# A change to a kernel

A Trainium2 kernel in raw Bass. Each change is traced through the code before it is run; then its result is given, and at the end why.

## The inputs

The reference program's inputs, by name, type and shape:

~~~text
dense_ctx: float32 [512, 16]
ids: int32 [512, 39]
tbl_0: float32 [12500, 32]
tbl_1: float32 [125000, 32]
tbl_2: float32 [1000, 32]
tbl_3: float32 [12500, 32]
tbl_4: float32 [12500, 32]
tbl_5: float32 [125000, 32]
tbl_6: float32 [1000, 32]
tbl_7: float32 [1250, 32]
tbl_8: float32 [125000, 32]
tbl_9: float32 [1000, 32]
tbl_10: float32 [1250, 32]
tbl_11: float32 [125000, 32]
tbl_12: float32 [12500, 32]
tbl_13: float32 [125000, 32]
tbl_14: float32 [12500, 32]
tbl_15: float32 [1000, 32]
tbl_16: float32 [1250, 32]
tbl_17: float32 [125000, 32]
tbl_18: float32 [1000, 32]
tbl_19: float32 [12500, 32]
tbl_20: float32 [1250, 32]
tbl_21: float32 [12500, 32]
tbl_22: float32 [1250, 32]
tbl_23: float32 [1000, 32]
tbl_24: float32 [1000, 32]
tbl_25: float32 [1000, 32]
tbl_26: float32 [12500, 32]
tbl_27: float32 [1000, 32]
tbl_28: float32 [12500, 32]
tbl_29: float32 [12500, 32]
tbl_30: float32 [1000, 32]
tbl_31: float32 [1000, 32]
tbl_32: float32 [12500, 32]
tbl_33: float32 [1250, 32]
tbl_34: float32 [1250, 32]
tbl_35: float32 [12500, 32]
tbl_36: float32 [12500, 32]
tbl_37: float32 [1000, 32]
tbl_38: float32 [12500, 32]
W_top1: float32 [757, 512]
b_top1: float32 [512]
W_top2: float32 [512, 256]
b_top2: float32 [256]
W_top3: float32 [256, 1]
L0_rec_w: float32 [32, 741, 32]
~~~

## The kernel

This version passes the check below.

~~~python
from contextlib import ExitStack
import numpy as np
import concourse.bass as bass
from concourse import mybir
ALU = mybir.AluOpType
ACT = mybir.ActivationFunctionType
BF16 = mybir.dt.bfloat16
F16 = mybir.dt.float16
F32 = mybir.dt.float32
I32 = mybir.dt.int32
U16 = mybir.dt.uint16
U8 = mybir.dt.uint8
P = 128
F = 39
K = 32
B = 512
NCHUNK = B // P
G = P // K
NBLK = -(-F // G)
NDENSE = 16
H1, H2 = 512, 256
M1, M2 = H1 // P, H2 // P
TABLE_ROWS = [12500, 125000, 1000, 12500, 12500, 125000, 1000, 1250, 125000, 1000, 1250, 125000, 12500,
              125000, 12500, 1000, 1250, 125000, 1000, 12500, 1250, 12500, 1250, 1000, 1000, 1000, 12500,
              1000, 12500, 12500, 1000, 1000, 12500, 1250, 1250, 12500, 12500, 1000, 12500]
HP = 125
LOOKED = [0, 1, 2, 4]
GATHERED = [J for J in range(NBLK) if J not in LOOKED]
NHOT = len(LOOKED)
SMALL = [f for f in range(F) if TABLE_ROWS[f] == 1000] + [f for f in range(F) if TABLE_ROWS[f] == 1250]
HOT_FIELDS = [SMALL[G * h:G * h + G] for h in range(NHOT)]
NSLICE = [TABLE_ROWS[fields[0]] // HP for fields in HOT_FIELDS]
assert all(TABLE_ROWS[f] == HP * n for fields, n in zip(HOT_FIELDS, NSLICE) for f in fields)
SLICE_BASE = [sum(NSLICE[:h]) for h in range(NHOT)]
ROW_SETS = sorted(set(NSLICE))
HOT_BUFS = 6
_rest = [f for f in range(F) if not any(f in fields for fields in HOT_FIELDS)]
BLOCKS = []
for _J in range(NBLK):
    if _J in LOOKED:
        BLOCKS.append(HOT_FIELDS[LOOKED.index(_J)])
    else:
        BLOCKS.append(_rest[:G])
        _rest = _rest[G:]
assert not _rest
FIELDS_IN = [len(fields) for fields in BLOCKS]
DIAGONAL = [[(0, 1), (0, 2), (1, 3)], [(2, 1), (3, 0), (3, 2)]]
LAST_DIAGONAL = [(2, 0), (0, 1), (1, 2)]
QUADS = []
for _J in range(NBLK):
    QUADS += [(_J, _I, FIELDS_IN[_J]) for _I in range(_J)]
    QUADS.append((_J, _J, 2 if FIELDS_IN[_J] == G else 1))
NQUAD = len(QUADS)
TILE_BASE = [sum(n for _, _, n in QUADS[:q]) for q in range(NQUAD + 1)]
NTILE = TILE_BASE[-1]
FIRST_QUAD = [min(q for q in range(NQUAD) if QUADS[q][0] == J) for J in range(NBLK)]
LAST_QUAD = [max(q for q in range(NQUAD) if QUADS[q][0] == J) for J in range(NBLK)]
W_BASE = [sum(J + 1 for J in range(_J)) for _J in range(NBLK + 1)]
WTILES = W_BASE[NBLK]
TBANKS = 6
XTILES = 12
RUNS, RUN_BANK, RUN_SLOT = [], [], []
for _q in range(NQUAD):
    _n = 2 if FIELDS_IN[QUADS[_q][0]] == G else 3
    for _i in range(0, QUADS[_q][2], _n):
        _k = sum(FIELDS_IN[QUADS[_run[0]][0]] == FIELDS_IN[QUADS[_q][0]] for _run in RUNS)
        RUNS.append((_q, _i, min(_n, QUADS[_q][2] - _i)))
        RUN_BANK.append(_n * (_k % (TBANKS // _n)))
        RUN_SLOT.append(_n * (_k % (XTILES // _n)))
NRUN = len(RUNS)
RUN_OF_TILE = [p for p, (_, _, n) in enumerate(RUNS) for _ in range(n)]
FIRST_TILE = [TILE_BASE[q] + i for q, i, _ in RUNS]
def run_ahead(p, at):
    return max([i + 1 for i in range(p) if at[i] < at[p] + RUNS[p][2] and at[p] < at[i] + RUNS[i][2]], default=0)
ZTILES = P // G
ZM = ZTILES // G
NZ = -(-NTILE // ZTILES)
ROUNDS = [[0, 1], [2, 3], [4]]
SEL_LAG = 2
KEEP_LEAD = 3
PACE = 2
Z_LAG = 2
PAUSE = 256
def sources(q):
    J, I, n = QUADS[q]
    if I < J:
        return [[(r, c) for c in range(G)] for r in range(n)]
    if FIELDS_IN[J] == G:
        return DIAGONAL
    return [LAST_DIAGONAL]
def source_rows(q, i):
    J, I, n = QUADS[q]
    if I < J:
        return slice(K * i, K * i + K)
    return slice(P // n * i, P // n * i + P // n)
def w_tile(q):
    J, I, _ = QUADS[q]
    return W_BASE[J] + I
def pair_of(a, b):
    i, j = min(a, b), max(a, b)
    return i * (2 * F - i - 1) // 2 + (j - i - 1)
def z_row(t, r):
    return (t // ZTILES) * P + (t % G) * K + (t % ZTILES // G) * G + r
_taken = {(TILE_BASE[q] + i, c) for q in range(NQUAD) for i, tile in enumerate(sources(q)) for _, c in tile}
_free = [z_row(t, c) for t in range(NTILE) for c in range(G) if (t, c) not in _taken]
DENSE_ROWS = []
while len(DENSE_ROWS) < NDENSE // 2:
    _a, _b = _free[:2]
    if _a // P == _b // P:
        DENSE_ROWS.append((min(_a, _b), abs(_a - _b)))
    _free = _free[2 if _a // P == _b // P else 1:]
DENSE_BLOCKS = sorted({first // P for first, _ in DENSE_ROWS})
def plan():
    steps, done = [], 0
    early = [(m, n) for n in range(len(ROUNDS)) for m in range(M1)]
    since = 0
    def sums(upto, exact):
        nonlocal done
        end = TILE_BASE[upto + 1] if upto >= 0 else 0
        while done < end and (exact or end - done >= G - done % G):
            n = min(G - done % G, end - done)
            steps.append(("sums", done, n))
            done += n
            if done % ZTILES == 0 or done == NTILE:
                steps.append(("z", (done - 1) // ZTILES, sum(s[0] == "sums" for s in steps)))
    def there(zb):
        names = [s[:2] for s in steps]
        return ("z", zb) in names and sum(s[0] == "quad" for s in names[names.index(("z", zb)):]) > Z_LAG
    steps += [("ids", 0), ("lower", 0), ("ids", 1), ("hot", 0, 0, 8), ("look", 0, 0, 3), ("lower", 1), ("ids", 2),
              ("look", 0, 3, 8), ("keep", 0), ("lower", 2), ("ids", 3), ("hot", 1, 0, 8), ("look", 1, 0, 8),
              ("lower", 3), ("keep", 1), ("hot", 2, 0, 8), ("look", 2, 0, 8), ("keep", 2), ("hot", 3, 0, 4),
              ("quad", 0), ("look", 3, 0, 2), ("hot", 3, 4, 6), ("quad", 1), ("look", 3, 2, 4), ("hot", 3, 6, 8),
              ("quad", 2), ("look", 3, 4, 6), ("hot", 3, 8, 10), ("quad", 3), ("look", 3, 6, 10), ("keep", 4),
              ("keep", 3)]
    sums(1, True)
    for q in range(4, NQUAD):
        J = QUADS[q][0]
        steps.append(("quad", q))
        since += 1
        for T in GATHERED[1:]:
            if q == FIRST_QUAD[T] - KEEP_LEAD:
                steps.append(("keep", T))
        near = any(0 < FIRST_QUAD[T] - KEEP_LEAD - q <= 1 for T in GATHERED)
        if early and since >= PACE and not near and all(there(zb) for zb in ROUNDS[early[0][1]]):
            steps.append(("early", *early.pop(0)))
            since = 0
        sums(q - SEL_LAG, False)
        sums(q - SEL_LAG - 1, True)
    sums(NQUAD - 2, True)
    steps += [("early", *e) for e in early]
    sums(NQUAD - 1, True)
    return steps
PLAN = plan()
TURNS = [s[1] for s in PLAN if s[0] == "keep"]
SUMS = [s for s in PLAN if s[0] == "sums"]
EARLY = [s[1:] for s in PLAN if s[0] == "early"]
SUMS_THROUGH = [next(i + 1 for i, s in enumerate(SUMS) if s[1] + s[2] >= FIRST_TILE[p] + RUNS[p][2])
                for p in range(NRUN)]
assert sorted(TURNS) == list(range(NBLK))
assert [T for T in TURNS if T in LOOKED] == LOOKED and [T for T in TURNS if T in GATHERED] == GATHERED
def turns(J):
    return TURNS.index(J) + 1
def lay_out_weights(w, W_top1):
    wst = np.zeros((G, K, WTILES, G, K), w.dtype)
    w1 = np.zeros((NZ * P, H1), W_top1.dtype)
    for q, (J, I, n) in enumerate(QUADS):
        for i, tile in enumerate(sources(q)):
            for src, c in tile:
                a, b = BLOCKS[J][src], BLOCKS[I][c]
                block = w[:, pair_of(a, b), :]
                wst[src, :, w_tile(q), c, :] = block if a > b else block.T
                w1[z_row(TILE_BASE[q] + i, c)] = W_top1[pair_of(a, b)]
    for i, (first, step) in enumerate(DENSE_ROWS):
        w1[first:first + step + 1:step] = W_top1[F * (F - 1) // 2 + 2 * i:][:2]
    return wst.reshape(P, WTILES * P), w1
def dlrm_tower(nc, tables, hot_tables, ids, hot_ids, dense_t, wst, w1, w2, columns, y):
    with ExitStack() as ctx:
        def sb(name, shape, dt=F32):
            return ctx.enter_context(nc.sbuf_tensor(name, shape, dt))
        def sem(name):
            return ctx.enter_context(nc.semaphore(name))
        ids_sb = sb("ids_sb", [P, NCHUNK * F], I32)
        ident = sb("ident", [P, P])
        sel = sb("sel", [P, ZM, K])
        gathered = {J: sb(f"gathered{J}", [P, NCHUNK, P]) for J in GATHERED}
        eT = sb("eT", [P, NBLK, B])
        w_sb = sb("w_sb", [P, WTILES, P])
        prod = sb("prod", [P, XTILES, B])
        row_int = {n: sb(f"row_int{n}", [P, n], I32) for n in ROW_SETS}
        row_of = {n: sb(f"row_of{n}", [P, n]) for n in ROW_SETS}
        hot_ids_sb = sb("hot_ids_sb", [NHOT * G, B], I32)
        ids16 = sb("ids16", [NHOT * G, B], F16)
        spread = sb("spread", [NHOT * G, NHOT * G, HP], F16)
        ids_half = [sb(f"ids_half{h}", [P, G, B], F16) for h in range(NHOT)]
        tabs = sb("tabs", [P, G * K * sum(NSLICE)])
        tab = [tabs[:, G * K * SLICE_BASE[h]:G * K * (SLICE_BASE[h] + NSLICE[h])].rearrange("p (f c) -> p f c", f=G)
               for h in range(NHOT)]
        upper = [tab[h].bitcast(BF16) for h in range(NHOT)]
        bytes_of = [tab[h].bitcast(U8) for h in range(NHOT)]
        lower = [[sb(f"lower{i}_{h}", [P, G, NSLICE[h] * K], BF16) for h in range(NHOT)] for i in range(2)]
        hot = [sb(f"hot{i}", [P, G, B], BF16) for i in range(HOT_BUFS)]
        columns_sb = sb("columns_sb", [P, M1 + 2 * M2])
        b1_sb = columns_sb[:, 0:M1]
        b2_sb = columns_sb[:, M1:M1 + M2]
        w3_sb = columns_sb[:, M1 + M2:]
        w1_sb = sb("w1_sb", [P, NZ, H1])
        w2_sb = sb("w2_sb", [P, M1, H2])
        z_sb = sb("z_sb", [P, NZ, B])
        pause = sb("pause", [P, PAUSE])
        h_early = [tabs[:, M1 * B * i:M1 * B * (i + 1)].rearrange("p (m b) -> p m b", m=M1) for i in range(2)]
        h1_sum = [prod[:, m, :] for m in range(M1)]
        h1_sb = [prod[:, M1 + m, :] for m in range(M1)]
        h2_sb = [prod[:, 2 * M1 + m, :] for m in range(M2)]
        y_sb = prod[0:1, 2 * M1 + M2, :]
        ps = ctx.enter_context(nc.psum_tensor("ps", [P, 8, B], F32))
        z_ps, side_ps = ps[:, 6, :], ps[:, 7, :]
        look_ps = [[ps[:, bank, :] for bank in banks] for banks in [(0, 1), (2, 3), (0, 1), (6, 7)]]
        ids_ps = [ps[0:HP, bank:bank + G, :] for bank in (0, 4, 4, 4)]
        h1_ps = [ps[:, bank, :] for bank in (1, 5, 2, 3)]
        h2_ps = [ps[:, bank, :] for bank in (0, 4)]
        y_ps = z_ps[0:1, :]
        ids_in = sem("ids_in")
        hot_ids_in = sem("hot_ids_in")
        tab_in = [sem(f"tab_in{h}") for h in range(NHOT)]
        w_in = [sem(f"w_in{J}") for J in range(NBLK)]
        mlp_in = sem("mlp_in")
        consts_zero = sem("consts_zero")
        consts_made = sem("consts_made")
        pad_zeroed = sem("pad_zeroed")
        rows_numbered = sem("rows_numbered")
        rows_made = sem("rows_made")
        ids16_made = sem("ids16_made")
        spread_made = sem("spread_made")
        ids_spread = sem("ids_spread")
        ids_half_made = sem("ids_half_made")
        lower_made = sem("lower_made")
        hot_made = sem("hot_made")
        hot_used = sem("hot_used")
        rows_in = {J: sem(f"rows_in{J}") for J in GATHERED}
        paused = sem("paused")
        turned = sem("turned")
        eT_made = sem("eT_made")
        t_made = sem("t_made")
        multiplied = sem("multiplied")
        summed = sem("summed")
        z_kept = sem("z_kept")
        dense_in = {zb: sem(f"dense_in{zb}") for zb in DENSE_BLOCKS}
        early_made = sem("early_made")
        early_kept = sem("early_kept")
        early_added = sem("early_added")
        h1_made = sem("h1_made")
        h1_added = sem("h1_added")
        h1_kept = sem("h1_kept")
        h2_made = sem("h2_made")
        h2_kept = sem("h2_kept")
        y_made = sem("y_made")
        y_kept = sem("y_kept")
        y_out = sem("y_out")
        mlp_loads = [(w1_sb[:, :, :], w1.rearrange("(k p) n -> p k n", p=P)),
                     (w2_sb[:, :, :], w2.rearrange("(k p) n -> p k n", p=P)),
                     (columns_sb[:, :], columns)]
        tab_pieces = [(0, 112), (112, HP)]
        hot_block = [(h, c) for h in range(NHOT) for c in range(NSLICE[h])]
        def wait_z(engine, zb):
            engine.wait_ge(z_kept, zb + 1)
            if zb in DENSE_BLOCKS:
                engine.wait_ge(dense_in[zb], 16 * sum(first // P == zb for first, _ in DENSE_ROWS))
        block = ctx.enter_context(nc.Block())
        @block.sync
        def _(sp):
            def load_table(h):
                for a, b in tab_pieces:
                    sp.dma_start(tab[h][a:b, :, :].rearrange("p f c -> p (f c)"),
                                 hot_tables[h][a:b, :]).then_inc(tab_in[h], 16)
            def load_w(J):
                a, b = W_BASE[J], W_BASE[J + 1]
                sp.dma_start(w_sb[:, a:b, :].rearrange("p t c -> p (t c)"),
                             wst[:, P * a:P * b]).then_inc(w_in[J], 16)
            sp.dma_start(ids_sb[:, :], ids).then_inc(ids_in, 16)
            sp.dma_start(hot_ids_sb[:, :], hot_ids).then_inc(hot_ids_in, 16)
            load_table(0)
            load_table(1)
            load_table(2)
            for J in range(3):
                load_w(J)
            load_table(3)
            for J in range(3, NBLK):
                load_w(J)
            for dst, src in mlp_loads:
                sp.dma_start(dst, src).then_inc(mlp_in, 16)
            for step in PLAN:
                if step[0] == "z" and step[1] in DENSE_BLOCKS:
                    sp.wait_ge(z_kept, step[1] + 1)
                    for i, (first, row_step) in enumerate(DENSE_ROWS):
                        if first // P == step[1]:
                            p = first % P
                            sp.dma_start(z_sb[p:p + row_step + 1:row_step, step[1], :],
                                         dense_t[2 * i:2 * i + 2, :]).then_inc(dense_in[step[1]], 16)
            sp.wait_ge(y_kept, 1)
            sp.dma_start(y.rearrange("b o -> o b"), y_sb).then_inc(y_out, 16)
            sp.wait_ge(y_out, 16)
        @block.gpsimd
        def _(pool):
            pool.memset(ident[:, :], 0.0).then_inc(consts_zero, 1)
            pool.memset(sel[:, :, :], 1.0).then_inc(consts_zero, 1)
            for n in ROW_SETS:
                pool.iota(row_int[n][:, :], pattern=[[1, n]], base=0, channel_multiplier=n).then_inc(rows_numbered, 1)
            pool.wait_ge(consts_zero, 2)
            pool.affine_select(out=ident[:, :], in_=ident[:, :], compare_op=ALU.not_equal, fill=1.0, base=0,
                               pattern=[[-1, P]], channel_multiplier=1).then_inc(consts_made, 1)
            pool.affine_select(out=sel[:, :, :], in_=sel[:, :, :], compare_op=ALU.is_ge, fill=0.0, base=0,
                               pattern=[[P, ZM], [-K, K]], channel_multiplier=1).then_inc(consts_made, 1)
            pool.wait_ge(consts_made, 2)
            pool.affine_select(out=sel[:, :, :], in_=sel[:, :, :], compare_op=ALU.is_ge, fill=0.0, base=K - 1,
                               pattern=[[-P, ZM], [K, K]], channel_multiplier=-1).then_inc(consts_made, 1)
            pool.wait_ge(ids_in, 16)
            fields = [(J, r) for J in GATHERED for r in range(FIELDS_IN[J])]
            pauses = 0
            for J, r in fields:
                f = BLOCKS[J][r]
                for b in range(NCHUNK):
                    pool.indirect_dma_start(
                        gathered[J][:, b, K * r:K * r + K], None, tables[f],
                        bass.IndirectOffsetOnAxis(ap=ids_sb[:, F * b + f:F * b + f + 1], axis=0),
                    ).then_inc(rows_in[J], 16)
                    if pauses:
                        pool.wait_ge(paused, pauses)
                    if (J, r, b) != (*fields[-1], NCHUNK - 1):
                        pool.memset(pause[:, :], 0.0).then_inc(paused, 1)
                        pauses += 1
            for i, (m, n) in enumerate(EARLY):
                if n > 0:
                    pool.wait_ge(early_kept, i + 1)
                    if n > 1:
                        pool.wait_ge(early_added, i - 2 * M1 + 1)
                    pool.tensor_tensor(h_early[0][:, m, :], h_early[0][:, m, :], h_early[1][:, m, :],
                                       ALU.add).then_inc(early_added, 1)
        @block.scalar
        def _(act):
            act.wait_ge(hot_ids_in, 16)
            act.activation(ids16[:, :], hot_ids_sb[:, :], ACT.Copy).then_inc(ids16_made, 1)
            act.wait_ge(rows_numbered, len(ROW_SETS))
            for n in ROW_SETS:
                act.activation(row_of[n][:, :], row_int[n][:, :], ACT.Copy).then_inc(rows_made, 1)
            for step in PLAN:
                if step[0] == "ids":
                    h = step[1]
                    act.wait_ge(ids_spread, h + 1)
                    act.activation(ids_half[h][0:HP, :, :], ids_ps[h], ACT.Copy).then_inc(ids_half_made, 1)
                elif step[0] == "lower":
                    h = step[1]
                    act.wait_ge(tab_in[h], 16 * len(tab_pieces))
                    for i in range(2):
                        act.activation(lower[i][h][0:HP, :, :], bytes_of[h][0:HP, :, 1 - i::4], ACT.Copy,
                                       scale=256.0 if i == 0 else 1.0).then_inc(lower_made, 1)
                elif step[0] == "keep":
                    J = step[1]
                    n = K * FIELDS_IN[J]
                    if J in LOOKED:
                        h = LOOKED.index(J)
                        act.wait_ge(hot_used, SLICE_BASE[h] + NSLICE[h])
                        words = eT[:, J, :]
                        act.activation(words.bitcast(BF16)[:, 1::2], look_ps[h][0], ACT.Copy)
                        act.activation(words.bitcast(U16)[:, 0::2], look_ps[h][1], ACT.Copy).then_inc(eT_made, 1)
                    else:
                        act.wait_ge(turned, GATHERED.index(J) + 1)
                        act.activation(eT[0:n, J, :], side_ps[0:n, :], ACT.Copy).then_inc(eT_made, 1)
                elif step[0] == "z":
                    act.wait_ge(summed, step[2])
                    act.activation(z_sb[:, step[1], :], z_ps, ACT.Copy).then_inc(z_kept, 1)
                elif step[0] == "early":
                    m, n = step[1:]
                    i = EARLY.index((m, n))
                    act.wait_ge(early_made, i + 1)
                    if n == 0:
                        act.wait_ge(mlp_in, 16 * len(mlp_loads))
                        act.wait_ge(lower_made, 2 * NHOT)
                        act.wait_ge(hot_used, len(hot_block))
                        act.activation(h_early[0][:, m, :], side_ps, ACT.Identity,
                                       bias=b1_sb[:, m:m + 1]).then_inc(early_kept, 1)
                    else:
                        if n > 1:
                            act.wait_ge(early_added, i - 2 * M1 + 1)
                        act.activation(h_early[1][:, m, :], side_ps, ACT.Copy).then_inc(early_kept, 1)
            for m in range(M1):
                act.wait_ge(h1_added, m + 1)
                act.activation(h1_sb[m], h1_sum[m], ACT.Relu).then_inc(h1_kept, 1)
            for m in range(M2):
                act.wait_ge(h2_made, m + 1)
                act.activation(h2_sb[m], h2_ps[m], ACT.Relu, bias=b2_sb[:, m:m + 1]).then_inc(h2_kept, 1)
            act.wait_ge(y_made, 1)
            act.activation(y_sb, y_ps, ACT.Copy).then_inc(y_kept, 1)
        @block.vector
        def _(dve):
            n = K * FIELDS_IN[NBLK - 1]
            dve.memset(eT[n:P, NBLK - 1, :], 0.0).then_inc(pad_zeroed, 1)
            dve.wait_ge(consts_made, 3)
            dve.tensor_copy(spread[:, :, :], ident[0:NHOT * G, 0:NHOT * G].rearrange("p (f o) -> p f o", o=1)
                            .broadcast_to([NHOT * G, NHOT * G, HP])).then_inc(spread_made, 1)
            for step in PLAN:
                if step[0] == "hot":
                    h, c0, c1 = step[1:]
                    if c0 == 0:
                        dve.wait_ge(rows_made, len(ROW_SETS))
                        dve.wait_ge(ids_half_made, h + 1)
                    for c in range(c0, c1):
                        n = SLICE_BASE[h] + c
                        if n >= HOT_BUFS:
                            dve.wait_ge(hot_used, n - HOT_BUFS + 1)
                        dve.tensor_scalar(hot[n % HOT_BUFS][0:HP, :, :], ids_half[h][0:HP, :, :],
                                          row_of[NSLICE[h]][0:HP, c:c + 1], None, ALU.is_equal).then_inc(hot_made, 1)
                elif step[0] == "quad":
                    q = step[1]
                    J, I, _ = QUADS[q]
                    for p in range(NRUN):
                        if RUNS[p][0] != q:
                            continue
                        n = RUNS[p][2]
                        dve.wait_ge(t_made, p + 1)
                        if q == FIRST_QUAD[J]:
                            dve.wait_ge(eT_made, turns(J))
                        if run_ahead(p, RUN_SLOT):
                            dve.wait_ge(summed, SUMS_THROUGH[run_ahead(p, RUN_SLOT) - 1])
                        s, x = RUN_BANK[p], RUN_SLOT[p]
                        dve.tensor_tensor(prod[:, x:x + n, :], ps[:, s:s + n, :],
                                          eT[:, I:I + 1, :].broadcast_to([P, n, B]), ALU.mult).then_inc(multiplied, 1)
            for m in range(M1):
                dve.wait_ge(h1_made, m + 1)
                if m == 0:
                    dve.wait_ge(early_kept, len(EARLY))
                    dve.wait_ge(early_added, M1 * (len(ROUNDS) - 1))
                    dve.wait_ge(summed, len(SUMS))
                dve.tensor_tensor(h1_sum[m], h1_ps[m], h_early[0][:, m, :], ALU.add).then_inc(h1_added, 1)
        @block.tensor
        def _(pe):
            side_used = [(eT_made, turns(LOOKED[-1]))]
            def side_free():
                while side_used:
                    pe.wait_ge(*side_used.pop())
            pe.wait_ge(consts_made, 3)
            pe.wait_ge(ids16_made, 1)
            pe.wait_ge(spread_made, 1)
            for step in PLAN:
                if step[0] == "ids":
                    h = step[1]
                    if h > 1:
                        pe.wait_ge(ids_half_made, h)
                    for r in range(G):
                        mm = pe.matmul(ids_ps[h][:, r, :], spread[:, G * h + r, :], ids16[:, :], start=True, stop=True)
                    mm.then_inc(ids_spread, 1)
                elif step[0] == "look":
                    h, c0, c1 = step[1:]
                    if c0 == 0:
                        pe.wait_ge(tab_in[h], 16 * len(tab_pieces))
                        pe.wait_ge(lower_made, 2 * (h + 1))
                        if h == 2:
                            pe.wait_ge(eT_made, turns(LOOKED[0]))
                    for c in range(c0, c1):
                        n = SLICE_BASE[h] + c
                        pe.wait_ge(hot_made, n + 1)
                        first, last = c == 0, c == NSLICE[h] - 1
                        for r in range(G):
                            pe.matmul(look_ps[h][0][K * r:K * r + K, :],
                                      upper[h][0:HP, r, 2 * K * c + 1:2 * K * c + 2 * K:2],
                                      hot[n % HOT_BUFS][0:HP, r, :], start=first, stop=last)
                        for i in range(2):
                            for r in range(G):
                                mm = pe.matmul(look_ps[h][1][K * r:K * r + K, :],
                                               lower[i][h][0:HP, r, K * c:K * c + K],
                                               hot[n % HOT_BUFS][0:HP, r, :],
                                               start=(first and i == 0), stop=(last and i == 1))
                        mm.then_inc(hot_used, 1)
                elif step[0] == "keep" and step[1] in GATHERED:
                    J = step[1]
                    n = K * FIELDS_IN[J]
                    pe.wait_ge(rows_in[J], 16 * FIELDS_IN[J] * NCHUNK)
                    side_free()
                    for b in range(NCHUNK):
                        mm = pe.transpose(side_ps[0:n, P * b:P * b + P], gathered[J][:, b, 0:n], ident[:, :])
                    mm.then_inc(turned, 1)
                    side_used.append((eT_made, turns(J)))
                elif step[0] == "quad":
                    q = step[1]
                    J, I, nt = QUADS[q]
                    if q == FIRST_QUAD[J]:
                        pe.wait_ge(eT_made, turns(J))
                        pe.wait_ge(w_in[J], 16)
                        if J == NBLK - 1:
                            pe.wait_ge(pad_zeroed, 1)
                    if q == 0:
                        pe.wait_ge(ids_half_made, NHOT)
                        pe.wait_ge(eT_made, turns(2))
                    for p in range(NRUN):
                        if RUNS[p][0] != q:
                            continue
                        _, first, n = RUNS[p]
                        if run_ahead(p, RUN_BANK):
                            pe.wait_ge(multiplied, run_ahead(p, RUN_BANK))
                        for i in range(first, first + n):
                            rows = source_rows(q, i)
                            mm = pe.matmul(ps[:, RUN_BANK[p] + i - first, :], w_sb[rows, w_tile(q), :],
                                           eT[rows, J, :], start=True, stop=True)
                        mm.then_inc(t_made, 1)
                elif step[0] == "sums":
                    for t in range(step[1], step[1] + step[2]):
                        p = RUN_OF_TILE[t]
                        u = t % ZTILES
                        if t == step[1] or p != RUN_OF_TILE[t - 1]:
                            pe.wait_ge(multiplied, p + 1)
                        if t == 0:
                            pe.wait_ge(eT_made, turns(4))
                        elif u == 0:
                            pe.wait_ge(z_kept, t // ZTILES)
                        mm = pe.matmul(z_ps[K * (u % G):K * (u % G) + K, :], sel[:, u // G, :],
                                       prod[:, RUN_SLOT[p] + t - FIRST_TILE[p], :],
                                       start=(u < G), stop=(u >= ZTILES - G or t >= NTILE - G))
                    mm.then_inc(summed, 1)
                elif step[0] == "early":
                    m, n = step[1:]
                    side_free()
                    if n == 0:
                        pe.wait_ge(mlp_in, 16 * len(mlp_loads))
                    for zb in ROUNDS[n]:
                        wait_z(pe, zb)
                        mm = pe.matmul(side_ps, w1_sb[:, zb, P * m:P * m + P], z_sb[:, zb, :],
                                       start=(zb == ROUNDS[n][0]), stop=(zb == ROUNDS[n][-1]))
                    mm.then_inc(early_made, 1)
                    side_used.append((early_kept, EARLY.index((m, n)) + 1))
            for m in range(M1):
                if m == 0:
                    wait_z(pe, NZ - 1)
                    pe.wait_ge(multiplied, NRUN)
                pe.matmul(h1_ps[m], w1_sb[:, NZ - 1, P * m:P * m + P], z_sb[:, NZ - 1, :],
                          start=True, stop=True).then_inc(h1_made, 1)
            for k in range(M1):
                pe.wait_ge(h1_kept, k + 1)
                for m in range(M2):
                    mm = pe.matmul(h2_ps[m], w2_sb[:, k, P * m:P * m + P], h1_sb[k],
                                   start=(k == 0), stop=(k == M1 - 1))
                    if k == M1 - 1:
                        mm.then_inc(h2_made, 1)
            for k in range(M2):
                pe.wait_ge(h2_kept, k + 1)
                mm = pe.matmul(y_ps, w3_sb[:, k:k + 1], h2_sb[k], start=(k == 0), stop=(k == M2 - 1))
            mm.then_inc(y_made, 1)
def kernel(**inputs):
    import concourse.bacc as bacc
    from concourse.bass_utils import run_bass_kernel_spmd
    a = {k: np.asarray(v) for k, v in inputs.items()}
    wst, w1 = lay_out_weights(a["L0_rec_w"], a["W_top1"])
    gathered_fields = [f for J in GATHERED for f in BLOCKS[J]]
    arrays = {f"tbl_{f}": np.ascontiguousarray(a[f"tbl_{f}"]) for f in gathered_fields}
    for h, fields in enumerate(HOT_FIELDS):
        arrays[f"hot_{h}"] = np.concatenate([a[f"tbl_{f}"].reshape(HP, -1) for f in fields], axis=1)
    arrays["ids"] = np.ascontiguousarray(a["ids"].reshape(NCHUNK, P, F).transpose(1, 0, 2).reshape(P, -1))
    arrays["hot_ids"] = np.ascontiguousarray(a["ids"].T[[f for fields in HOT_FIELDS for f in fields]])
    arrays["dense_t"] = np.ascontiguousarray(a["dense_ctx"].T)
    arrays["wst"], arrays["w1"] = wst, w1
    arrays["w2"] = np.ascontiguousarray(a["W_top2"])
    arrays["columns"] = np.concatenate(
        [a[n].reshape(-1, P).T for n in ("b_top1", "b_top2", "W_top3")], axis=1)
    nc = bacc.Bacc("TRN2", target_bir_lowering=False, num_devices=1)
    ap = {name: nc.dram_tensor(name, v.shape, mybir.dt.from_np(v.dtype), kind="ExternalInput").ap()
          for name, v in arrays.items()}
    y = nc.dram_tensor("y", (B, 1), F32, kind="ExternalOutput").ap()
    dlrm_tower(nc, {f: ap[f"tbl_{f}"] for f in gathered_fields}, [ap[f"hot_{h}"] for h in range(NHOT)],
               *(ap[n] for n in ("ids", "hot_ids", "dense_t", "wst", "w1", "w2", "columns")), y)
    r = run_bass_kernel_spmd(nc, [arrays], core_ids=[0])
    return r.results[0]["y"]
~~~

## The check

Each version is built for the chip and then run in the instruction-level simulator with its race detector on. The run must end, and the outputs must be finite and agree with the reference within bounds. A version can fail by a data race, a semaphore race, a deadlock, NaN or inf, wrong values, a read of memory that it has not written, or a refusal by the build. The simulator fills memory that was never written with NaN and refuses most reads of bytes that still belong to an earlier tile.

## Change 1, to the kernel above

~~~diff
--- before.py
+++ after.py
@@ -81,6 +81,7 @@
 PACE = 2
 Z_LAG = 2
 PAUSE = 256
+WARM = [2, 2]
 def sources(q):
     J, I, n = QUADS[q]
     if I < J:
@@ -437,6 +438,12 @@
             def side_free():
                 while side_used:
                     pe.wait_ge(*side_used.pop())
+            def keep_warm(bank, n):
+                zeros = eT[K * FIELDS_IN[NBLK - 1]:P, NBLK - 1, :]
+                for _ in range(n):
+                    pe.matmul(ps[:, bank, 0:B // 2], zeros[:, 0:P], zeros[:, 0:B // 2], start=True, stop=True)
+            pe.wait_ge(pad_zeroed, 1)
+            keep_warm(2, WARM[0])
             pe.wait_ge(consts_made, 3)
             pe.wait_ge(ids16_made, 1)
             pe.wait_ge(spread_made, 1)
@@ -448,6 +455,9 @@
                     for r in range(G):
                         mm = pe.matmul(ids_ps[h][:, r, :], spread[:, G * h + r, :], ids16[:, :], start=True, stop=True)
                     mm.then_inc(ids_spread, 1)
+                    if h == 1:
+                        pe.wait_ge(ids_half_made, 1)
+                        keep_warm(2, WARM[1])
                 elif step[0] == "look":
                     h, c0, c1 = step[1:]
                     if c0 == 0:
~~~

### Trace

1. Hunks in order.
   - Hunk 1 adds the constant `WARM = [2, 2]`.
   - Hunk 2 adds the helper `keep_warm(bank, n)` to the tensor queue, then `pe.wait_ge(pad_zeroed, 1)` and `keep_warm(2, WARM[0])` ahead of the `consts_made` wait. It reads `eT[96:128, 9, :]` and writes `ps[:, 2, 0:256]`.
   - Hunk 3 adds, after the four matmuls of `ids` step h = 1, `pe.wait_ge(ids_half_made, 1)` and `keep_warm(2, WARM[1])`. It touches the same source and the same bank 2.

2. Shapes. F = 39 and G = 4 give NBLK = 10, and `FIELDS_IN[9]` = 3, so K * 3 = 96. `zeros` is 32 partitions from 96 by 512 columns. The stationary operand is `zeros[:, 0:128]` and the moving one is `zeros[:, 0:256]`, both fp32 with 32 rows from partition 96. The output is 128 partitions by 256 fp32 columns, which is 1 KiB inside one 2 KiB bank. The Trainium skill (TensorE) puts row tiles at starts 0/32/64/96, and the quads already use rows 96:128 through `source_rows(q, 3)`. The operands are legal. No SBUF is added.

3. Who writes the source before the first read? `dve.memset(eT[n:P, NBLK - 1, :], 0.0).then_inc(pad_zeroed, 1)` with n = 96 writes exactly these bytes, and all 512 columns. The new wait for 1 covers it.

4. Is anything else written there later? The `keep` of J = 9 writes `eT[0:n, J, :]` with n = 96, so partitions 0 to 95 only. The looked-up keeps write whole columns, but of J = 0, 1, 2, 4. The zeros therefore stay for the second burst, and every product is 0 * 0 = 0, which is finite.

5. Could the early wait hang? The memset is the first vector instruction and stands ahead of `dve.wait_ge(consts_made, 3)`, so it depends on nothing. The older `pad_zeroed` wait at J == 9 is met by the same single increment; no counter is consumed, so no semaphore ambiguity arises.

6. First burst, bank 2. No engine has used PSUM yet. Next, `ids` 0 writes banks 0 to 3 through `ids_ps[0]`, and r = 2 lands in bank 2 with `start=True`. Both writers are on the tensor queue. The burst uses row tile 96, the ids matmul rows 0:16. Could these overlap in bank 2? The Trainium skill (PSUM) warns that writes from different row tiles must not meet in one bank × quadrant. Between them stand the waits on `consts_made`, `ids16_made` and `spread_made`, then r = 0 and r = 1, 512 columns each into banks 0 and 1. The same page says matmuls start and complete in program order, so the burst has completed once r = 1 has, and r = 2 follows with its writes in issue order. The margin is not a semaphore, yet an actual overlap has no room here.

7. Does leftover data matter? `ids` 0 covers partitions 0:125 and all 512 columns; its `start=True` clears the bits in every quadrant. ACT reads `ps[0:HP, ...]`, so the zeros on partitions 125:128 are never read.

8. Second burst against ACT's read of bank 2. `act.activation(ids_half[0][0:HP, :, :], ids_ps[0], ...)` reads banks 0 to 3 and increments `ids_half_made` to 1 on completion. The new wait asks for 1, and only the h = 0 activation can provide the first increment because ACT runs them in PLAN order. Without this line the burst would race; with it the read is over.

9. Can that wait deadlock? PLAN begins ids 0, lower 0, ids 1, hot 0, look 0. ACT's `ids` 0 needs `ids_spread` 1, given before the `ids` 1 step on the tensor queue, and it precedes `lower` 0, so no table is needed. The tensor queue's `ids` 1 increment is issued before the wait. No cycle forms.

10. Who else touches bank 2 during the second burst? ACT's `ids` 1 read is banks 4 to 7. Look 0 uses banks 0 and 1. The next user is look 1, `look_ps[1]` = banks 2 and 3, on the same tensor queue after all of look 0's eight slices. Its first slice has `start=first` on each 32-partition output, clearing the bits for the whole bank in each quadrant, so the burst adds nothing. ACT's `keep` 1 reads bank 2 after `hot_used` reaches 16, far later.

11. Later users of bank 2. Quads begin after `eT_made` reaches `turns(2)`, and h1 uses bank 2 only at the end; neither order has changed.

12. Weighing. The riskiest access is the second burst into bank 2 while ACT may still read it, and `pe.wait_ge(ids_half_made, 1)` closes it. The source is closed by `pe.wait_ge(pad_zeroed, 1)`. A small doubt stays over the row-tile handover in step 6. The forecast is that the version passes.

Verdict before the run: it passes the check (chance of passing: 91 in 100).

### Result

The version failed with a data race.

~~~text
PsumBankConflict: PSUM bank conflict (core 0): PE WRITE(ps) and the earlier PE WRITE(ps) both use PSUM bank 2, partitions 0-31, and nothing orders them: the earlier instruction is PE instruction #2 and engine PE is only synchronized with PE instructions through #0. PSUM collision: two Tensor Engine matmuls from different row tiles (stationary operands at SBUF partitions 96 and 0, tiling mode 32x128) write the same PSUM bank quadrant (partitions 0-127 and 0-124) without ordering. The PE array runs different row tiles of one tiling mode concurrently; on trn2 this is NRT error 1004 (PSUM_COLLISION) at 4 or more fp32 columns per matmul and silently wrong sums at 1-2 columns.
Prior Instruction I-1074 :  PE Matmult out=[dt.float32@ps_set+1024:[[4096, 128], [1, 256]]] in=[dt.float32@eT_set+496128:[[5120, 32], [1, 256]], dt.float32@eT_set+496128:[[5120, 32], [1, 128]]] start_tensor_calc=True stop_tensor_calc=True tile_size=(32, 128) tile_position=(96, 0) 
Current Instruction I-1080 :  PE Matmult out=[dt.float32@ps_set+1024:[[4096, 125], [1, 512]]] in=[dt.float16@ids16_set:[[512, 16], [1, 512]], dt.float16@spread_set+250:[[2000, 16], [1, 125]]] start_tensor_calc=True stop_tensor_calc=True tile_size=(32, 128) tile_position=(0, 0) 
  F
~~~

## Trying a fix

The message names two PE writes to bank 2, partitions 0-31: instruction #2, a burst matmul from row tile 96, and I-1080, `ids` 0 with r = 2 from row tile 0. Step 6 saw this pair but took queue order and the gap for ordering. The waits on `consts_made`, `ids16_made` and `spread_made` count other engines' work, so PE is synchronized with itself only through #0. The line at fault is `keep_warm(2, WARM[0])`, which has no completion signal. A repair can supply a semaphore raised by the burst's last matmul and a wait before `ids` 0. Moving the burst to another bank would still meet row tile 0 there in banks 0 to 3. The second burst also signals nothing before look 1 reuses bank 2, so it gets a wait too.

~~~diff
--- before.py
+++ after.py
@@ -229,4 +229,5 @@
         consts_made = sem("consts_made")
         pad_zeroed = sem("pad_zeroed")
+        warmed = sem("warmed")
         rows_numbered = sem("rows_numbered")
         rows_made = sem("rows_made")
@@ -442,5 +443,6 @@
                 zeros = eT[K * FIELDS_IN[NBLK - 1]:P, NBLK - 1, :]
                 for _ in range(n):
-                    pe.matmul(ps[:, bank, 0:B // 2], zeros[:, 0:P], zeros[:, 0:B // 2], start=True, stop=True)
+                    mm = pe.matmul(ps[:, bank, 0:B // 2], zeros[:, 0:P], zeros[:, 0:B // 2], start=True, stop=True)
+                mm.then_inc(warmed, 1)
             pe.wait_ge(pad_zeroed, 1)
             keep_warm(2, WARM[0])
@@ -448,4 +450,5 @@
             pe.wait_ge(ids16_made, 1)
             pe.wait_ge(spread_made, 1)
+            pe.wait_ge(warmed, 1)
             for step in PLAN:
                 if step[0] == "ids":
@@ -464,4 +467,6 @@
                         pe.wait_ge(tab_in[h], 16 * len(tab_pieces))
                         pe.wait_ge(lower_made, 2 * (h + 1))
+                        if h == 1:
+                            pe.wait_ge(warmed, 2)
                         if h == 2:
                             pe.wait_ge(eT_made, turns(LOOKED[0]))
~~~

The wait for 1 holds `ids` 0 until the last matmul of the first burst has completed, and the wait for 2 does the same for look 1. Both increments are issued ahead of their waits on the same queue, so neither can hang, and the second increment follows the wait for 1, so the count is unambiguous. One semaphore is added. The second burst is already behind `ids` 0 through `ids_spread` and `ids_half_made`. A further hidden conflict is the small remaining risk. Chance of passing: 93 in 100.

The patched version passed the check.

The pass confirms that the wait for 1 orders the first burst before `ids` 0; the patched version was not run on a chip. That wait cures the fault and gives up any overlap of the burst with `ids` 0. The rule does not require a place ahead of all of `ids` 0: only r = 2 writes bank 2, so a wait just before that matmul would give the order that the message asks for. The wait for 2 is not needed: look 1 waits for `hot_made` 9, which rests on `hot_used` 3, raised by look 0 after the second burst. Matmuls complete in program order, so that chain already puts look 1 after the burst. Neither wait was tested alone.

## Why change 1 failed

The deciding rule is on the Trainium skill's PSUM page and in the message: different row tiles may not access one bank at the same time, and software must order them. Queue order is not enough there. Before the change no burst stood ahead of `ids` 0, and its matmuls all start at partition 0, so they share one row tile.

An overlap on a chip raises error 1004. Whether these two would overlap, with r = 0 and r = 1 issued between, is not run and not settled.

The trace in hindsight. Step 6 found the right pair and the right warning, then closed them with "The margin is not a semaphore, yet an actual overlap has no room here." That the burst completes before r = 1 does not help, because nothing holds r = 2 until r = 1 has completed. Starting and completing in program order does not keep two matmuls from running at once, and between row tiles the PSUM page leaves synchronization to software. The printed code of the change shows no `then_inc` in `keep_warm`, source partitions 96:128 against 0:16, and `ids_ps[0]` spanning banks 0 to 3.

Step 12 repeated the error by ranking the second burst as riskiest. That burst follows `pe.wait_ge(ids_half_made, 1)`, which also orders it after the bank-2 ids matmul, because the activation waited on `ids_spread`. The patched version supplies the same kind of chain for the first burst through `warmed`. Steps 8 and 9 hold.

To carry over. When filler matmuls are added to the tensor queue, compare the start partition of their operands with that of every other matmul, earlier or later, that writes the same PSUM bank and quadrant. If the row tiles differ and the tiling mode is the same, look for an explicit drain between them or a semaphore chain from the completion of the earlier matmul, or of a matmul issued after it, to a wait ahead of the later one; issue order and intervening matmuls alone do not count as either.
